# A change to a kernel

A Trainium2 kernel in raw Bass. Each change is traced through the code before it is run; then its result is given, and at the end why.

## The inputs

The reference program's inputs, by name, type and shape:

~~~text
x: float32 [4, 512, 128]
cond_1024: float32 [4, 128]
ctx_1024: float32 [4, 77, 128]
mask_BxS2_bf1: bool [4, 77]
mask_SxS_bk0: bool [512, 512]
L0_xcond_adaLN_W: float32 [128, 1152]
L0_xcond_adaLN_b: float32 [1152]
L0_xcond_norm1_w: float32 [128]
L0_xcond_qkv_W: float32 [128, 384]
L0_xcond_attn_out_W: float32 [128, 128]
L0_xcond_normc_w: float32 [128]
L0_xcond_cq_W: float32 [128, 128]
L0_xcond_ck_W: float32 [128, 128]
L0_xcond_cv_W: float32 [128, 128]
L0_xcond_co_W: float32 [128, 128]
L0_xcond_norm2_w: float32 [128]
L0_xcond_mlp_W1: float32 [128, 512]
L0_xcond_mlp_b1: float32 [512]
L0_xcond_mlp_W2: float32 [512, 128]
L0_xcond_mlp_b2: float32 [128]
L1_xcond_w_ada: float32 [128, 1152]
L1_xcond_b_ada: float32 [1152]
L1_xcond_w_qkv: float32 [128, 384]
L1_xcond_b_qkv: float32 [384]
L1_xcond_w_so: float32 [128, 128]
L1_xcond_b_so: float32 [128]
L1_xcond_w_q: float32 [128, 128]
L1_xcond_b_q: float32 [128]
L1_xcond_w_kv: float32 [128, 256]
L1_xcond_b_kv: float32 [256]
L1_xcond_w_co: float32 [128, 128]
L1_xcond_b_co: float32 [128]
L1_xcond_w_m1: float32 [128, 1024]
L1_xcond_b_m1: float32 [1024]
L1_xcond_w_m2: float32 [512, 128]
L1_xcond_b_m2: float32 [128]
L2_xcond_Wq: float32 [128, 128]
L2_xcond_bq: float32 [128]
L2_xcond_Wkv: float32 [128, 256]
L2_xcond_bkv: float32 [256]
L2_xcond_Wp: float32 [128, 128]
L2_xcond_bp: float32 [128]
L2_xcond_Wss_q: float32 [128, 256]
L2_xcond_bss_q: float32 [256]
L2_xcond_Wss_kv: float32 [128, 256]
L2_xcond_bss_kv: float32 [256]
L3_xcond_ada_w: float32 [128, 768]
L3_xcond_ada_b: float32 [768]
L3_xcond_qkv_w: float32 [128, 384]
L3_xcond_qkv_b: float32 [384]
L3_xcond_self_o_w: float32 [128, 128]
L3_xcond_self_o_b: float32 [128]
L3_xcond_norm2_g: float32 [128]
L3_xcond_norm2_b: float32 [128]
L3_xcond_q_w: float32 [128, 128]
L3_xcond_q_b: float32 [128]
L3_xcond_kv_w: float32 [128, 256]
L3_xcond_kv_b: float32 [256]
L3_xcond_cross_o_w: float32 [128, 128]
L3_xcond_cross_o_b: float32 [128]
L3_xcond_mlp_w1: float32 [128, 512]
L3_xcond_mlp_b1: float32 [512]
L3_xcond_mlp_w2: float32 [512, 128]
L3_xcond_mlp_b2: float32 [128]
~~~

## The kernel

This version passes the check below. Parts that the changes do not touch are left out, as marked.

~~~python
import numpy as np
import concourse.bass as bass
from concourse import mybir
from contextlib import ExitStack
f32, bf16, u8 = mybir.dt.float32, mybir.dt.bfloat16, mybir.dt.uint8
ALU, ACT, AX = mybir.AluOpType, mybir.ActivationFunctionType, mybir.AxisListType
B, L, C, H, D, LC = 4, 512, 128, 16, 8, 77
PT = 128
NT = L // PT
G = 4
ITEMS = B * (H // G)
COMBOS = 6
E2 = 2
ROWS8 = 8
HALF64 = D * ROWS8
MAXR = COMBOS
MAXP = 2
SCALE = float(np.float32(1.0) / np.sqrt(np.float32(D)))
NEG = -float(2 ** 100)
LOW = -3.0e38
SHIFT = 32
WIN = 64
ADA = [("L0_xcond_adaLN_W", 9), ("L1_xcond_w_ada", 9), ("L2_xcond_Wss_q", 2), ("L2_xcond_Wss_kv", 2),
       ("L3_xcond_ada_w", 6)]
WTS = [("L0_xcond_qkv_W", 3), ("L0_xcond_attn_out_W", 1), ("L0_xcond_cq_W", 1), ("L0_xcond_ck_W", 1),
# ... lines 26 to 31 left out
VECS = [("L0_xcond_adaLN_b", 9), ("L0_xcond_norm1_w", 1), ("L0_xcond_normc_w", 1), ("L0_xcond_norm2_w", 1),
# ... lines 33 to 37 left out
GATES = [("L0_xcond_adaLN_b", 2), ("L0_xcond_adaLN_b", 5), ("L0_xcond_adaLN_b", 8), ("L1_xcond_b_ada", 2),
         ("L1_xcond_b_ada", 5), ("L1_xcond_b_ada", 8), ("L3_xcond_ada_b", 2), ("L3_xcond_ada_b", 5)]
ROWS = [("L0_xcond_mlp_b2", 0), ("L1_xcond_b_qkv", 2), ("L1_xcond_b_so", 0), ("L1_xcond_b_kv", 1),
# ... lines 41 to 43 left out
def starts(table):
    at, n = {}, 0
    for name, k in table:
        at[name] = n
        n += k
    return at, n
ADA_AT, N_ADA = starts(ADA)
WTS_AT, N_WTS = starts(WTS)
VEC_AT, N_VEC = starts(VECS)
N_W0 = WTS_AT["L1_xcond_w_qkv"]
PHASES = [
# ... lines 55 to 70 left out
EPS = [1e-5, 1e-5, 1e-5, 1e-6, 1e-6, 1e-6, 1e-5, 1e-6, 1e-6, 1e-6]
LN_KV = 10
SELF, WINDOW, CROSS = "self", "window", "cross"
ATTS = [dict(kind=SELF, mask=True), dict(kind=CROSS, kc=0, mask=True), dict(kind=WINDOW),
        dict(kind=CROSS, kc=1, topk=True), dict(kind=CROSS, kc=2), dict(kind=SELF), dict(kind=CROSS, kc=3)]
CONTEXT = [("L0_xcond_ck_W", 0, "L0_xcond_cv_W", 0, None, None),
# ... lines 77 to 79 left out
BIAS_AT = {e: i for i, e in enumerate(ROWS)}
N_ROWS = len(ROWS)
# ... lines 82 to 86 left out
N = ITEMS * len(ATTS)
NQ = 6
NP = 3
TOPK0 = ITEMS * 3
def full(n):
    return 0 <= n < N and ATTS[n // ITEMS]["KT"] > 1
LOAD_Q = {0: -17, 1: -16}
M_SLOT = [n - (2 if full(n) else 3) for n in range(N)]
for n in range(2, N):
    LOAD_Q[n] = 4 * (M_SLOT[n] - 1)
def att(n):
    return ATTS[n // ITEMS]
def sample(n):
    return n // G % B
def group(n):
    return n % G ^ 1
def running(steps):
    out, total = [], 0
    for k in steps:
        out.append(total)
        total += k
    return out
U0 = running(att(n)["KT"] for n in range(N))
def buffer_total(n, of):
    return sum(of(m) for m in range(n % NQ, n + 1, NQ))
LOADED = [buffer_total(n, lambda m: 16 if att(m)["kind"] == CROSS else 32) for n in range(N)]
MAX_ROWS = [buffer_total(n, lambda m: 64 if att(m)["KT"] > 1 else 0) for n in range(N)]
POST, LN, PROJ, MLP, LATER = {}, {}, {}, {}, {}
Q_FIRST = -30
for k, after in enumerate(([1], [2, 3], [4], [5, 6], [7], [8], [9])):
    for s in range(B):
        last_item = ITEMS * k + G * s + G - 1
        q = 4 * (last_item + 1) + (2 if ATTS[k]["KT"] > 1 else 0)
        for p in after:
            if "post" in PHASES[p]:
                POST[p, s] = q
                q += 3
            LATER[p, s] = 0 if ATTS[k]["KT"] > 1 else 1
            LN[p, s] = q
            q += 5 + LATER[p, s]
            if "mlp" in PHASES[p]:
                MLP[p, s] = q
                q += 8 if PHASES[p]["mlp"][5] else 6
            else:
                PROJ[p, s] = q
for s, q in enumerate((-28, -23, 0, 14)):
    LN[0, s] = q
    LATER[0, s] = 0
    PROJ[0, s] = q + 5
Q_LAST = MLP[9, B - 1] + 8
AT_VEC, AT_MOD0, AT_ROT, AT_MASKS, AT_TURN_MASKS, AT_SCALES, AT_BIAS = -29, -27, -26, -16, -12, 2, 8
MODS_IN = {-15: range(2, 7), -14: range(7, 12), -13: range(12, 17), -7: range(17, 20), -6: range(20, 24),
           -5: range(24, 28)}
AT_MODS = -4
AT_FIRST_ROWS, AT_C_ROWS, AT_MASK_ROWS, AT_KW_ROWS, AT_W1, AT_W2, W2_STEPS = {1: -5, 2: 0, 3: 1}, 3, 6, 16, -7, 6, 8
GATE_AT = [4, 10, 12, 16, 20, 24, 28, 36]
CTX_AT = [4, 22, 30, 38]
CTN_AT = 26
assert len(set(LN.values())) == len(LN)
def in_order(table):
    return sorted(table, key=lambda e: (table[e], e))
POST_NTH = {e: i for i, e in enumerate(in_order(POST))}
LN_NTH = {e: i for i, e in enumerate(in_order(LN))}
MLP_NTH = {e: i for i, e in enumerate(in_order(MLP))}
SIDES = {(p, s, side): (PROJ[p, s] + side, side) for p, s in PROJ
         for side in range(2 if PHASES[p].get("kv") else 1)}
SIDE_NTH = {e: i for i, e in enumerate(in_order(SIDES))}
def at(table, q):
    return [e for e in in_order(table) if table[e] == q]
def after_stats(q, steps):
    return [e for e in in_order(LN) if LN[e] + steps + LATER[e] == q]
def written(p, s, side):
    i = SIDE_NTH[p, s, side]
    return i % NP, 48 * (i // NP + 1)
def chunks(n, r, half):
    out = []
    for m in (n + 2, n + 3):
        if 0 <= m < N and M_SLOT[m] == n:
            if full(m):
                out += [(m, 4 * r + 2 * half), (m, 4 * r + 2 * half + 1)]
            elif r % 2 == 0 and half == 0:
                out += [(m, r), (m, r + 1)]
    return out
def next_scores(n, r, half):
    if full(n):
        m, kt = (n, r + 1) if r < 3 else (n + 1, 0)
        return [(m, kt, half)] if m < N else []
    if not 0 <= n + 1 < N:
        return []
    if full(n + 1):
        return [(n + 1, 0, half)] if r == 3 else []
    return [(n + 1, 0, r // 2)] if r % 2 == 0 and half == 0 else []
def max_turn(n, r, half):
    if r == 0 and half == 1 and full(n + 1):
        return n + 1
    if 0 <= n + 2 < N and not full(n + 2) and (r, half) == ((2, 1) if ATTS[(n + 2) // ITEMS].get("topk") else (1, 0)):
        return n + 2
    return None
def since(eng, sem, count):
    if count > 0:
        eng.wait_ge(sem, count)
STEPS = [(AT_VEC, "cond"), (AT_MOD0, "scale0"), (AT_ROT, "rot"), (AT_MASKS, "mask"), (AT_SCALES, "scales"),
# ... lines 189 to 191 left out
DVES = {name: i + 1 for i, (_, name) in enumerate(sorted(STEPS, key=lambda e: e[0]))}
FILLS = {name: i + 1 for i, name in enumerate(("BRAW", "V", "MP", "ONES", "VC", "HALF"))}
PROJ_OF = {PHASES[p]["att"]: p for p in range(len(PHASES)) if "att" in PHASES[p]}
def build(nc, x, ctx_in, mask_kv, mask_ss, ada, wts, vecs, bias_rows, rope, ident_in, select_in, fixed_in,
          minus_in, out):
    stack = ExitStack()
    with stack:
        def sb(name, shape, dt=f32):
            return stack.enter_context(nc.sbuf_tensor(name, shape, dt))
        def sem(name):
            return stack.enter_context(nc.semaphore(name))
        heads = E2 * G * E2
        scr_shape = (B, E2, G, E2, D, ROWS8, L)
        q_scr = nc.dram_tensor("q_scr", scr_shape, bf16, kind="Internal").ap()
        k_scr = nc.dram_tensor("k_scr", scr_shape, bf16, kind="Internal").ap()
        kw_scr = nc.dram_tensor("kw_scr", scr_shape, bf16, kind="Internal").ap()
        c_scr = nc.dram_tensor("c_scr", (len(CONTEXT), E2, G, E2, D, ROWS8, B * LC), bf16, kind="Internal").ap()
        fixed = fixed_in.bitcast(bf16)
        X = sb("X", [PT, B, NT, C])
        W = sb("W", [C, N_WTS, C])
        COL = sb("COL", [C, N_VEC])
        BRAW = sb("BRAW", [PT, C])
        BPART = sb("BPART", [PT, C], bf16)
        BREST = sb("BREST", [PT, C])
        SELECT = sb("SELECT", [PT, PARTS3 + N_ROWS])
        ROWSEL = sb("ROWSEL", [PT, N_ROWS], bf16)
        BIAS3 = sb("BIAS3", [PT, C], bf16)
        ONES = sb("ONES", [PT, PT])
        GCOL = sb("GCOL", [C, len(GATES), B])
        GATE = sb("GATE", [PT, len(GATES), B, C])
        SCSH = sb("SCSH", [C, 2, 11, B])
        IDF = sb("IDF", [PT, PT])
        IDB = sb("IDB", [PT, PT], bf16)
        IDNEG = sb("IDNEG", [PT, PT], bf16)
        IDX = sb("IDX", [PT, PT], bf16)
        MROW = sb("MROW", [2, B, LC], bf16)
        WROT = sb("WROT", [C, 2, C])
        QS = sb("QS", [PT, NQ, E2, L], bf16)
        KS = sb("KS", [PT, NQ, E2, L], bf16)
        KC = sb("KC", [PT, 2, E2 * G, B * LC], bf16)
        P = sb("P", [PT, 2, G, L])
        UT = sb("UT", [PT, NT, L])
        VW = sb("VW", [PT, (D + 1) * (1 + B * NT * H)])
        VCW = sb("VCW", [LC, (D + 1) * (1 + len(CONTEXT) * B * H)])
        V = VW[:, D + 1:].rearrange("p (b t h d) -> p b t h d", b=B, t=NT, h=H)
        VC = VCW[:, D + 1:].rearrange("p (l b h d) -> p l b h d", l=len(CONTEXT), b=B, h=H)
        OTS = sb("OTS", [PT, 2, L])
        ON = sb("ON", [PT, B, NT, C])
        SHARE = sb("SHARE", [PT, 6144], bf16)
        COS = SHARE[:, 0:1024].bitcast(f32)
        SIN = SHARE[:, 1024:2048].bitcast(f32)
        MASKN = SHARE[:, 2048:4096].rearrange("p (t k) -> p t k", t=NT)
        MASKT = SHARE[:, 4096:6144].rearrange("p (t k) -> p t k", t=NT)
        MASKX = sb("MASKX", [PT, NT, L], bf16)
        REST = SHARE[:, 0:4 * NT * G * LC].rearrange("p (u t h k) -> p u t h k", u=4, t=NT, h=G)
        XN = sb("XN", [PT, 2, NT, C])
        HT = sb("HT", [C, 2, L + SHIFT])
        OT_ = sb("OT_", [C, 2, L])
        TMP = sb("TMP", [PT, NT, C])
        RA = sb("RA", [C, 2, L])
        PARTS = sb("PARTS", [C, NP, PARTS3, L], bf16)
        V8 = sb("V8", [PT, 4, NT, G, 8])
        V8B = sb("V8B", [PT, 2, G, 8])
        TK = sb("TK", [PT, NT, G, LC])
        JUNK = sb("JUNK", [PT, 2, L], bf16)
        MP = sb("MP", [PT, 4, NT, PT], bf16)
        MTS = sb("MTS", [PT, 4, L], bf16)
        MINUS = sb("MINUS", [PT, E2, PT], bf16)
        RC = sb("RC", [PT, 2, NT, G, 2])
        STAT = sb("STAT", [PT, NT, 6])
        MV = sb("MV", [PT, 2, NT, 2])
        RSTD = sb("RSTD", [PT, 2, NT])
        CSTAT = sb("CSTAT", [PT, NT, 6])
        CMV = sb("CMV", [PT, NT, 2])
        CRSTD = sb("CRSTD", [PT, NT])
        VE = sb("VE", [PT, 2, NT])
        HALF = sb("HALF", [PT, NT])
        COND = sb("COND", [C, 3, B])
        MODS = sb("MODS", [C, N_ADA, B])
        PF = P[:, :, :, :].rearrange("p a b c -> p (a b c)")
        ADAW = PF[:, 0:28 * C].rearrange("p (n c) -> p n c", c=C)
        MSKU = PF[:, 28 * C:32 * C].bitcast(u8).rearrange("p (t k) -> p t k", t=NT)
        UF = UT[:, :, :].rearrange("p a b -> p (a b)")
        CTX = UF[0:LC, 0:B * C].rearrange("p (b c) -> p b c", b=B)
        CTN = UF[0:LC, B * C:2 * B * C].rearrange("p (b c) -> p b c", b=B)
        CXT, CZT, CREST = (UF[:, 2 * B * C + i * B * LC:2 * B * C + (i + 1) * B * LC] for i in range(3))
        TKF = TK[:, :, :, :].rearrange("p a b c -> p (a b c)")
        DIAG = TKF[:, 0:2 * B * C].rearrange("p (n b c) -> p n b c", n=2, b=B)
        MKU = TKF[0:2, 2 * B * C:2 * B * C + LC].bitcast(u8)
        VROW = XN[:, 0, 0, :]
        KCF = KC[:, 1, :, :].rearrange("p a b -> p (a b)")
        CPARTS = [KCF[:, i * 3 * B * LC:(i + 1) * 3 * B * LC].rearrange("p (s k) -> p s k", s=3) for i in range(2)]
        a_bank = [stack.enter_context(nc.psum_tensor(f"a_bank{i}", [PT, 512], f32)) for i in range(4)]
        d_bank = [stack.enter_context(nc.psum_tensor(f"d_bank{i}", [PT, 512], f32)) for i in range(3)]
        o_bank = stack.enter_context(nc.psum_tensor("o_bank", [PT, 512], f32))
        a_filled, a_drained, d_filled, d_drained = (
            sem(n) for n in ("a_filled", "a_drained", "d_filled", "d_drained"))
        A_OF, D_OF = {}, {}
        a_seen, d_seen = [0], [0]
        def a_new(what):
            A_OF[what] = len(A_OF)
            return A_OF[what]
        def d_new(what):
            D_OF[what] = len(D_OF)
            return D_OF[what]
        def a_next(what):
            assert A_OF[what] == a_seen[0], (what, A_OF[what], a_seen[0])
            a_seen[0] += 1
            return A_OF[what]
        def d_next(what):
            assert D_OF[what] == d_seen[0], (what, D_OF[what], d_seen[0])
            d_seen[0] += 1
            return D_OF[what]
# ... lines 305 to 308 left out
        rows_fixed = [sem(f"rows_fixed{s}") for s in range(B)]
# ... lines 310 to 312 left out
        filled, cond_exp, set_dve, dve_step, pool_step = (
            sem(n) for n in ("filled", "cond_exp", "set_dve", "dve_step", "pool_step"))
# ... lines 315 to 318 left out
        max_rows = [sem(f"max_rows{b}") for b in range(NQ)]
# ... lines 320 to 328 left out
        def wt(name, chunk=0):
            return W[:, WTS_AT[name] + chunk, :]
        def col(name, chunk=0):
            i = VEC_AT[name] + chunk
            return COL[:, i:i + 1]
        def w_ready(eng, name):
            at_ = WTS_AT[name]
            if at_ < N_W0:
                eng.wait_ge(ld_w0 if at_ < 3 else ld_w1, 16)
            else:
                eng.wait_ge(ld_w2, 16 * W2_STEPS)
        def channels(t):
            return t.rearrange("p g e d s t -> (p g e d) s t")
        def rows_of(t):
            return t.rearrange("p g e d s t -> (p g e) d s t")
        block = stack.enter_context(nc.Block())
        @block.tensor
        def _(pe):
            def key_of(n, h):
                e, pr = h % E2, h // E2
                rows = slice(e * HALF64, e * HALF64 + HALF64)
                it, u = sample(n), group(n)
                if att(n)["kind"] == CROSS:
                    return KC[rows, att(n)["kc"] % 2, pr * G + u, it * LC:it * LC + LC]
                return KS[rows, n % NQ, pr, :]
            def query_of(n, h):
                e, pr = h % E2, h // E2
                return QS[e * HALF64:e * HALF64 + HALF64, n % NQ, pr, :]
# ... lines 357 to 381 left out
            def turn_max(n):
                pe.wait_ge(max_split, n + 1)
                i = a_new(("max", n))
                since(pe, a_drained, i - 3)
                for qt in range(NT):
                    mm = pe.transpose(a_bank[i % 4][:, :].bitcast(bf16)[:, qt * PT:qt * PT + PT],
                                      MP[:, n % 4, qt, :], IDB[:, :])
                mm.then_inc(a_filled, 1)
            def t_scores(n, kt, pr):
                a = att(n)
                kind, KP = a["kind"], a["KP"]
                masked, topk = a.get("mask") and kind == SELF, a.get("topk")
                if kt == 0 and pr == 0:
                    if n == 0:
                        pe.wait_ge(mask_swapped, 32)
                    if kind == SELF:
                        pe.wait_ge(max_rows[n % NQ], MAX_ROWS[n])
                    else:
                        pe.wait_ge(a_drained, A_OF["max", n] + 1)
# ... lines 401 to 443 left out
            def value_of(n, h, t):
                it, head, wide = sample(n), group(n) * G + h, (1 - n % 2) * (D + 1)
                if att(n)["kind"] == CROSS:
                    i, v = (att(n)["kc"] * B + it) * H + head, VCW
                else:
                    i, v = (it * NT + t) * H + head, VW
                return v[:, (i + 1) * (D + 1) - wide:(i + 2) * (D + 1)]
# ... lines 451 to 467 left out
            def turn_out(n):
                pe.wait_ge(ot_copied, n // 2 + 1)
                i = d_new(("out", n))
                since(pe, d_drained, i - 2)
                for qt in range(NT):
                    mm = pe.transpose(d_bank[i % 3][:, qt * PT:qt * PT + PT], OTS[:, n // 2 % 2, qt * PT:qt * PT + PT],
                                      IDF[:, :])
                mm.then_inc(d_filled, 1)
# ... lines 476 to 489 left out
            def turn_on(p, s):
                i = a_new(("on", p, s))
                pe.wait_ge(d_drained, D_OF["out", ITEMS * PHASES[p - 1]["att"] + G * s + G - 1] + 1)
                since(pe, a_drained, i - 3)
                for t in range(NT):
                    mm = pe.transpose(a_bank[i % 4][:, t * PT:t * PT + PT], ON[:, s, t, :], IDF[:, :])
                mm.then_inc(a_filled, 1)
            def bias_to(o, what, tokens, columns):
                sel = ROWSEL[:, BIAS_AT[what]:BIAS_AT[what] + 1].broadcast_to([PT, tokens])
                src = BIAS3[:, None, :].broadcast_to([PT, columns // C, C])
                pe.matmul(o, sel, src, start=True, stop=False)
# ... lines 501 to 513 left out
            def turn_xn(p, s):
                pe.wait_ge(xn_ready, LN_NTH[p, s] + 1)
                i = a_new(("xn", p, s))
                since(pe, a_drained, i - 3)
                for t in range(NT):
                    mm = pe.transpose(a_bank[i % 4][:, t * PT:t * PT + PT], XN[:, LN_NTH[p, s] % 2, t, :], IDF[:, :])
                mm.then_inc(a_filled, 1)
            def h_of(p, s):
                off = SHIFT if PHASES[p].get("roll") else 0
                return HT[:, LN_NTH[p, s] % 2, off:off + L]
            def project(p, s, side):
# ... lines 525 to 527 left out
                if PHASES[p].get("rope"):
                    pe.wait_ge(set_dve, DVES["rot"])
                    for w, what in ((wt(name, side), "side"), (WROT[:, side, :], "rot")):
                        i = d_new((what, p, s, side))
# ... lines 532 to 538 left out
            def project_v(p, s):
                name, bias = PHASES[p]["proj"]
                i = a_new(("v", p, s))
                since(pe, a_drained, i - 3)
                o = a_bank[i % 4]
                if bias:
                    bias_to(o[:, :], (bias, 2), PT, L)
                for t in range(NT):
                    mm = pe.matmul(o[:, t * C:t * C + C], h_of(p, s)[:, t * PT:t * PT + PT], wt(name, 2),
                                   start=not bias, stop=not bias or t == NT - 1)
                mm.then_inc(a_filled, 1)
# ... lines 550 to 580 left out
            def turn_context(src, what):
                i = a_new((what,))
                since(pe, a_drained, i - 3)
                for b in range(B):
                    mm = pe.transpose(a_bank[i % 4][:, b * LC:b * LC + LC], src[:, b, :], IDF[0:LC, 0:LC])
                mm.then_inc(a_filled, 1)
            def context_key(l):
                kw, kc, _, _, _, _ = CONTEXT[l]
                w_ready(pe, kw)
                src = CZT if l == 2 else CXT
                pe.wait_ge(a_drained, A_OF["czt" if l == 2 else "cxt",] + 1)
                i = a_new(("ctx_k", l))
                since(pe, a_drained, i - 3)
                pe.matmul(a_bank[i % 4][:, 0:B * LC], wt(kw, kc), src, start=True, stop=True).then_inc(a_filled, 1)
# ... lines 595 to 607 left out
            def modulation(bank, those):
                for n in those:
                    raw = n < ADA_AT["L1_xcond_w_ada"]
                    mm = pe.matmul(bank[:, n * B:n * B + B], ADAW[:, n, :], COND[:, 0 if raw else 2, :],
                                   start=True, stop=True)
                return mm
            def setup(q):
# ... lines 615 to 622 left out
                if q == AT_MOD0:
                    pe.wait_ge(ld_ada0, 16)
                    pe.wait_ge(set_dve, DVES["cond"])
                    i = d_new(("mod0",))
                    modulation(d_bank[i % 3], range(2)).then_inc(d_filled, 1)
                if q in MODS_IN:
                    pe.wait_ge(ld_ada, 16)
                    modulation(o_bank, MODS_IN[q]).then_inc(mod_done, 1)
                if q == AT_TURN_MASKS:
                    pe.wait_ge(set_dve, DVES["mask"])
                    for kt in range(NT):
                        i = a_new(("mask", kt))
# ... lines 635 to 639 left out
                for n, g in enumerate(GATE_AT):
                    if q == g + 1:
                        pe.wait_ge(filled, FILLS["ONES"])
                        pe.wait_ge(set_dve, DVES[f"diag{n}"])
                        i = a_new(("gate", n))
                        since(pe, a_drained, i - 3)
# ... lines 646 to 650 left out
                if q == CTN_AT + 1:
                    pe.wait_ge(set_dve, DVES["ctxn"])
                    turn_context(CTN, "czt")
                for l, c in enumerate(CTX_AT):
                    if q == c:
                        if l == 1:
                            pe.wait_ge(set_dve, DVES["bias"])
                        context_key(l)
                    if q == c + 1:
# ... lines 660 to 688 left out
                    if PHASES[p]["mlp"][5]:
                        down(p, s, 1)
            for q in range(Q_FIRST, Q_LAST):
                n, r = divmod(q, 4)
                slot(n, r, 0)
                setup(q)
                job(q)
                slot(n, r, 1)
        @block.scalar
        def _(act):
            ACT_ID, ACT_EXP = ACT.Identity, ACT.Exp
            act.preload_act_table(ACT_EXP)
            for f, scr in enumerate((q_scr, k_scr)):
                act.dma_start(rows_of(scr[0])[:, :, MAXR:ROWS8, :],
                              fixed[f][None].broadcast_to([heads, D, MAXP, L])).then_inc(rows_fixed[0], 16)
            def exps(n, kt, pr):
                KP, i = att(n)["KP"], U0[n] + kt
                since(act, pv_done, i - 1)
                for h in (2 * pr, 2 * pr + 1):
                    t = a_next(("t", n, kt, h))
                    act.wait_ge(a_filled, t + 1)
                    act.activation(P[0:KP, i % 2, h, :], a_bank[t % 4][0:KP, :], ACT_EXP, scale=SCALE
                                   ).then_inc(a_drained, 1)
            def copy_max(n):
                i = a_next(("max", n))
                if n >= 4 and att(n - 4)["KT"] > 1:
                    act.wait_ge(max_rows[(n - 4) % NQ], MAX_ROWS[n - 4])
                act.wait_ge(a_filled, i + 1)
                act.activation(MTS[:, n % 4, :], a_bank[i % 4][:, :].bitcast(bf16)[:, 0:L], ACT.Copy
                               ).then_inc(a_drained, 1)
            def copy_out(n):
                act.wait_ge(pv_done, U0[n] + att(n)["KT"])
                if n >= 4:
                    act.wait_ge(d_filled, D_OF["out", n - 4] + 1)
                act.activation(OTS[:, n // 2 % 2, :], o_bank[:, :], ACT.Copy).then_inc(ot_copied, 1)
            def slot(n, r, half):
                if r == 0 and half == 0 and full(n - 1) and n % 2 == 0:
                    copy_out(n - 1)
                for m, kt, pr in next_scores(n, r, half):
                    exps(m, kt, pr)
                m = max_turn(n, r, half)
                if m is not None:
                    copy_max(m)
                if half and r == 1 and 0 <= n < N and not full(n) and n % 2:
                    copy_out(n)
            def copy_on(p, s):
                i = a_next(("on", p, s))
                act.wait_ge(a_filled, i + 1)
                j = POST_NTH[p, s]
                if j >= 2:
                    act.wait_ge(d_filled, D_OF[("post",) + in_order(POST)[j - 2]] + 1)
                o = a_bank[i % 4]
                if PHASES[p - 1].get("roll"):
                    act.activation(OT_[:, j % 2, SHIFT:L], o[:, 0:L - SHIFT], ACT.Copy)
                    act.activation(OT_[:, j % 2, 0:SHIFT], o[:, L - SHIFT:L], ACT.Copy).then_inc(a_drained, 1)
                else:
                    act.activation(OT_[:, j % 2, :], o[:, :], ACT.Copy).then_inc(a_drained, 1)
            def h_free(p, s):
                ph = PHASES[p]
                if "mlp" in ph:
                    if ph["mlp"][5]:
                        act.wait_ge(d_filled, D_OF["up", p, s, NT - 1] + 1)
                    else:
                        act.wait_ge(a_filled, A_OF["up", p, s, NT - 1] + 1)
                elif ph.get("kv"):
                    act.wait_ge(a_filled, A_OF["v", p, s] + 1)
                else:
                    act.wait_ge(a_filled, A_OF["side", p, s, 0] + 1)
            def scaled(p, s):
                ln, j = PHASES[p]["ln"], LN_NTH[p, s]
                sc, sh = SCSH[:, 0, ln, s:s + 1], SCSH[:, 1, ln, s:s + 1]
                i = a_next(("xn", p, s))
                act.wait_ge(a_filled, i + 1)
                act.wait_ge(set_dve, DVES["scale0" if ln == 0 else "scales"])
                if j >= 2:
                    h_free(*in_order(LN)[j - 2])
                if PHASES[p].get("roll"):
                    act.activation(HT[:, j % 2, L:L + SHIFT], a_bank[i % 4][:, 0:SHIFT], ACT_ID, scale=sc, bias=sh)
                act.activation(HT[:, j % 2, 0:L], a_bank[i % 4][:, :], ACT_ID, scale=sc, bias=sh
                               ).then_inc(a_drained, 1)
# ... lines 769 to 784 left out
            def second_part(p, s, side):
                j = SIDE_NTH[p, s, side]
                act.wait_ge(rest1, j + 1)
                act.activation(PARTS[:, j % NP, 1, :], RA[:, j % 2, :], ACT.Copy).then_inc(part2, 1)
            def copy_v(p, s):
                i = a_next(("v", p, s))
                if p == 0 and s == 0:
                    act.wait_ge(filled, FILLS["V"])
                act.wait_ge(a_filled, i + 1)
                act.activation(V[:, s, :, :, 0:D].rearrange("p t h d -> p (t h) d"),
                               a_bank[i % 4][:, :].rearrange("p (h d) -> p h d", d=D), ACT.Copy
                               ).then_inc(a_drained, 1)
            def mlp(p, s):
                w1, b1, _, _, _, glu = PHASES[p]["mlp"]
                j = MLP_NTH[p, s]
                if j:
                    act.wait_ge(d_filled, D_OF[("down",) + in_order(MLP)[j - 1] + (1,)] + 1)
                else:
                    act.wait_ge(set_dve, DVES["part3_3"])
                for c in range(NT):
                    i = a_next(("up", p, s, c))
                    act.wait_ge(a_filled, i + 1)
                    act.activation(UT[:, c, :], a_bank[i % 4][:, :], ACT.Silu if glu else ACT.Gelu_apprx_tanh,
                                   bias=col(b1, c)).then_inc(a_drained, 1)
            def setup(q):
                if q == AT_VEC:
                    i = a_next(("vec",))
                    act.wait_ge(a_filled, i + 1)
                    act.activation(COL[:, :], a_bank[i % 4][:, 0:N_VEC], ACT.Copy).then_inc(a_drained, 1)
                    act.wait_ge(a_drained, i + 1)
                    act.activation(COND[:, 1, :], COL[:, VEC_AT["cond_1024"]:VEC_AT["cond_1024"] + B], ACT_EXP,
                                   scale=-1.0).then_inc(cond_exp, 1)
                if q == AT_MODS:
                    act.wait_ge(mod_done, len(MODS_IN))
                    act.activation(MODS[:, 2:N_ADA, :], o_bank[:, 2 * B:N_ADA * B].rearrange("p (n b) -> p n b", b=B),
                                   ACT.Copy).then_inc(mod_copied, 1)
                if q == AT_TURN_MASKS:
                    for kt in range(NT):
                        i = a_next(("mask", kt))
                        act.wait_ge(a_filled, i + 1)
                        act.activation(MASKT[:, kt, :], a_bank[i % 4][:, :].bitcast(bf16)[:, 0:L], ACT.Copy
                                       ).then_inc(a_drained, 1)
                for n, g in enumerate(GATE_AT):
                    if q == g + 1:
                        i = a_next(("gate", n))
# ... lines 830 to 836 left out
                if q == CTN_AT + 1:
                    i = a_next(("czt",))
                    act.wait_ge(a_filled, i + 1)
                    act.wait_ge(set_dve, DVES["scales"])
                    for b in range(B):
                        mm = act.activation(CZT[:, b * LC:b * LC + LC], a_bank[i % 4][:, b * LC:b * LC + LC], ACT_ID,
                                            scale=SCSH[:, 0, LN_KV, b:b + 1], bias=SCSH[:, 1, LN_KV, b:b + 1])
                    mm.then_inc(a_drained, 1)
                for l, c in enumerate(CTX_AT):
                    kb = CONTEXT[l][4]
                    if q == c:
# ... lines 848 to 850 left out
                        if l >= 1:
                            act.wait_ge(set_dve, DVES[f"part3_{l - 1}"])
                        act.wait_ge(a_filled, i + 1)
                        kw = {"bias": col(kb)} if kb else {}
# ... lines 855 to 865 left out
                    if q == c + 2:
                        act.wait_ge(set_dve, DVES[f"rest_{l}"])
                        act.activation(CPARTS[l % 2][:, 1], CREST, ACT.Copy).then_inc(ctx_part2, 1)
            def job(q):
# ... lines 870 to 881 left out
                for p, s in at(MLP, q):
                    mlp(p, s)
                for p, s in at(PROJ, q - 2):
                    second_part(p, s, 0)
                for p, s in at(PROJ, q - 3):
                    if PHASES[p].get("kv"):
                        second_part(p, s, 1)
# ... lines 889 to 894 left out
        @block.vector
        def _(dve):
            steps = [0]
            def link(i):
                steps[0] += 1
                i.then_inc(dve_step, 1)
                dve.wait_ge(dve_step, steps[0])
            def reduce(n, c):
                a, u = att(n), n % 4
                kind = a["kind"]
                if c == 0:
                    since(dve, max_split, n - 3)
                if a.get("topk"):
                    top16(n, c)
                    return
                i = d_next(("m", n, c))
                dve.wait_ge(d_filled, i + 1)
                ps = d_bank[i % 3]
                if kind == SELF:
                    qt, h = divmod(c, G)
                    o = V8[:, u, qt, h, 0:1]
                    if a.get("mask"):
                        before = (n, c - 2) if c >= 2 else (n - 1, a["CM"] - 2 + c)
                        if before[0] >= 0:
                            dve.wait_ge(d_drained, D_OF[("m",) + before] + 1)
# ... lines 920 to 926 left out
                else:
                    o = V8[:, u, c // 2 * 2:c // 2 * 2 + 2, :, 0].rearrange("p t (r e) -> p t r e", e=E2)
                    mm = dve.tensor_reduce(o[:, :, :, c % 2],
                                           ps[:, :].rearrange("p (t r k) -> p t r k", t=2, r=2)[:, :, :, 0:LC],
                                           AX.X, ALU.max)
                mm.then_inc(d_drained, 1)
            def top16(n, c):
                u, i0 = n % 4, 4 * (n - TOPK0) + c
                i = d_next(("m", n, c))
                ps = d_bank[i % 3][:, :].rearrange("p (h k) -> p h k", h=G)
                if not i0:
                    dve.wait_ge(a_filled, A_OF["gate", len(GATES) - 1] + 1)
                dve.wait_ge(d_filled, i + 1)
                since(dve, rest_marked, i0 - 3)
                for j in range(G):
                    qt, h = c // 2 * 2 + j // 2, j % 2 * 2 + c % 2
                    mm = dve.max(V8[:, u, qt, h, :], ps[:, j, 0:LC])
                mm.then_inc(top_found, 1)
                if i0:
                    dve.wait_ge(d_drained, D_OF["m", n if c else n - 1, (c - 1) % 4] + 1)
                    for j in range(G):
                        mm = dve.max(V8B[:, (c - 1) % 2, j, :], TK[:, (c - 1) % NT, j, :])
                    mm.then_inc(top_found, 1)
                dve.wait_ge(top_found, 2 * i0 + 1)
                for j in range(G):
                    qt, h = c // 2 * 2 + j // 2, j % 2 * 2 + c % 2
                    mm = dve.match_replace(TK[:, c, j, :], V8[:, u, qt, h, :], ps[:, j, 0:LC], LOW)
                mm.then_inc(d_drained, 1)
                if i0:
                    dve.wait_ge(top_found, 2 * i0 + 2)
                    for j in range(G):
                        mm = dve.match_replace(TK[:, (c - 1) % NT, j, :], V8B[:, (c - 1) % 2, j, :],
                                               TK[:, (c - 1) % NT, j, :], LOW)
                    mm.then_inc(top_marked, 1)
                else:
                    dve.sem_inc(top_found, 1)
                if n == TOPK0 + ITEMS - 1 and c == 3:
                    dve.wait_ge(d_drained, i + 1)
                    for j in range(G):
                        mm = dve.max(V8B[:, c % 2, j, :], TK[:, c, j, :])
                    link(mm)
                    for j in range(G):
                        mm = dve.match_replace(TK[:, c, j, :], V8B[:, c % 2, j, :], TK[:, c, j, :], LOW)
                    mm.then_inc(top_marked, 1)
# ... lines 971 to 983 left out
            def slot(n, r, half):
                for m, c in chunks(n, r, half):
                    reduce(m, c)
                if half and r == 3 and 0 <= n < N and not full(n) and n % 2:
                    norm(n)
                if half and r == 1 and full(n - 1) and n % 2 == 0:
                    norm(n - 1)
# ... lines 991 to 1004 left out
            def stats(p, s):
                j = LN_NTH[p, s] % 2
                if p == 0:
                    dve.wait_ge(ld_x[s], 16)
                for t in range(NT):
                    mm = dve.bn_stats(STAT[:, t, :], X[:, s, t, :])
                link(mm)
                for t in range(NT):
                    mm = dve.bn_aggr(MV[:, j, t, :], STAT[:, t, :])
                mm.then_inc(stats_ready, 1)
            def normalise(p, s):
                i = LN_NTH[p, s]
                j = i % 2
                dve.wait_ge(rstd_ready, i + 1)
                if i >= 2:
                    dve.wait_ge(a_filled, A_OF[("xn",) + in_order(LN)[i - 2]] + 1)
                for t in range(NT):
                    mm = dve.tensor_scalar(XN[:, j, t, :], X[:, s, t, :], MV[:, j, t, 0:1], RSTD[:, j, t:t + 1],
                                           ALU.subtract, ALU.mult)
                mm.then_inc(xn_ready, 1)
# ... lines 1025 to 1038 left out
            def rest_one(p, s, side):
                j = SIDE_NTH[p, s, side]
                if PHASES[p].get("rope"):
                    dve.wait_ge(roped_part1, j + 1)
                else:
                    dve.wait_ge(a_drained, A_OF["side", p, s, side] + 1)
                dve.tensor_tensor(RA[:, j % 2, :], RA[:, j % 2, :], PARTS[:, j % NP, 0, :], ALU.subtract
                                  ).then_inc(rest1, 1)
            def third_part(p, s, side):
                j = SIDE_NTH[p, s, side]
                dve.wait_ge(part2, j + 1)
                dve.tensor_tensor(PARTS[:, j % NP, 2, :], RA[:, j % 2, :], PARTS[:, j % NP, 1, :], ALU.subtract
                                  ).then_inc(part3, 1)
            def glu(p, s):
                b1 = PHASES[p]["mlp"][1]
                for c in range(NT):
                    i = d_next(("up", p, s, c))
                    dve.wait_ge(a_drained, A_OF["up", p, s, c] + 1)
                    dve.wait_ge(d_filled, i + 1)
                    dve.scalar_tensor_tensor(out=UT[:, c, :], in0=d_bank[i % 3][:, :], scalar=col(b1, NT + c),
                                             in1=UT[:, c, :], op0=ALU.add, op1=ALU.mult).then_inc(d_drained, 1)
# ... lines 1060 to 1075 left out
            def put(src, kind, ln, ada_name, chunk, bias_name, plus=0.0):
                return dve.tensor_scalar(SCSH[:, kind, ln, :], src[:, ADA_AT[ada_name] + chunk, :],
                                         col(bias_name, chunk), plus, ALU.add, ALU.add)
            def layer0_scale(src, j, w):
                put(src, 1, j, "L0_xcond_adaLN_W", 3 * j, "L0_xcond_adaLN_b")
                link(put(src, 0, j, "L0_xcond_adaLN_W", 3 * j + 1, "L0_xcond_adaLN_b", 1.0))
                return dve.tensor_scalar(SCSH[:, 0, j, :], SCSH[:, 0, j, :], col(w), None, ALU.mult)
# ... lines 1083 to 1105 left out
            def bias_parts():
                dve.wait_ge(ld_bias, 64)
                dve.tensor_copy(ROWSEL[:, :], SELECT[:, PARTS3:PARTS3 + N_ROWS])
                link(dve.tensor_copy(BPART[:, :], BRAW[:, :]))
                link(dve.tensor_tensor(BREST[:, :], BRAW[:, :], BPART[:, :], ALU.subtract))
                link(dve.tensor_scalar(BRAW[:, :], BPART[:, :], SELECT[:, 0:1], None, ALU.mult))
                link(dve.tensor_copy(BPART[:, :], BREST[:, :]))
                link(dve.tensor_tensor(BREST[:, :], BREST[:, :], BPART[:, :], ALU.subtract))
                link(dve.scalar_tensor_tensor(out=BRAW[:, :], in0=BPART[:, :], scalar=SELECT[:, 1:2], in1=BRAW[:, :],
                                              op0=ALU.mult, op1=ALU.add))
                dve.scalar_tensor_tensor(out=BIAS3[:, :], in0=BREST[:, :], scalar=SELECT[:, 2:3], in1=BRAW[:, :],
                                         op0=ALU.mult, op1=ALU.add).then_inc(set_dve, 1)
            def diag(n):
                if n >= 2:
                    dve.wait_ge(a_filled, A_OF["gate", n - 2] + 1)
                dve.tensor_tensor(DIAG[:, n % 2, :, :], IDF[:, None, :].broadcast_to([C, B, C]),
                                  GCOL[:, n, :][:, :, None].broadcast_to([C, B, C]), ALU.mult).then_inc(set_dve, 1)
            def context_stats():
                for b in range(B):
                    mm = dve.bn_stats(CSTAT[0:LC, b, :], CTX[:, b, :])
                link(mm)
                for b in range(B):
                    mm = dve.bn_aggr(CMV[0:LC, b, :], CSTAT[0:LC, b, :])
                mm.then_inc(set_dve, 1)
            def normalise_context():
                dve.wait_ge(ctx_rstd, 1)
                for b in range(B):
                    mm = dve.tensor_scalar(CTN[:, b, :], CTX[:, b, :], CMV[0:LC, b, 0:1], CRSTD[0:LC, b:b + 1],
                                           ALU.subtract, ALU.mult)
                mm.then_inc(set_dve, 1)
            def setup(q):
                if q == AT_VEC:
# ... lines 1138 to 1146 left out
                    link(dve.reciprocal(COND[:, 1, :], COND[:, 1, :]))
                    dve.tensor_tensor(COND[:, 2, :], cond, COND[:, 1, :], ALU.mult).then_inc(set_dve, 1)
                if q == AT_MOD0:
                    i = d_next(("mod0",))
                    dve.wait_ge(d_filled, i + 1)
                    layer0_scale(d_bank[i % 3][:, 0:128].rearrange("p (n b) -> p n b", b=B), 0, "L0_xcond_norm1_w"
                                 ).then_inc(set_dve, 1)
                    dve.sem_inc(d_drained, 1)
                if q == AT_ROT:
                    dve.wait_ge(ld_w0, 16)
                    for j in range(2):
# ... lines 1158 to 1160 left out
                        mm = dve.tensor_copy(o[:, :, D // 2:D], w[:, :, 0:D // 2])
                    mm.then_inc(set_dve, 1)
                if q == AT_MASKS:
                    dve.wait_ge(ld_mask, 32)
                    dve.tensor_scalar(MROW[:, :, :].rearrange("p b k -> p (b k)"), MKU, -NEG, NEG, ALU.mult, ALU.add)
                    dve.tensor_scalar(MASKN, MSKU, -NEG, NEG, ALU.mult, ALU.add).then_inc(set_dve, 1)
                if q == AT_SCALES:
                    scales()
# ... lines 1169 to 1177 left out
                for l, c in enumerate(CTX_AT):
                    if q == c + 1:
                        dve.wait_ge(a_drained, A_OF["ctx_k", l] + 1)
                        dve.tensor_tensor(CREST, CREST, CPARTS[l % 2][:, 0], ALU.subtract).then_inc(set_dve, 1)
                    if q == c + 3:
                        dve.wait_ge(ctx_part2, l + 1)
                        dve.tensor_tensor(CPARTS[l % 2][:, 2], CREST, CPARTS[l % 2][:, 1], ALU.subtract
                                          ).then_inc(set_dve, 1)
            def job(q):
                for p, s in at(POST, q - 2):
# ... lines 1188 to 1226 left out
        def _(pool):
            def fill(tile, value):
                pool.memset(tile, value).then_inc(filled, 1)
# ... lines 1230 to 1236 left out
            def link(i):
                steps[0] += 1
                i.then_inc(pool_step, 1)
                pool.wait_ge(pool_step, steps[0])
            def mark(n, c):
                u = n % 4
                if c == 0:
                    pool.wait_ge(a_filled, A_OF["t", n - 4, att(n - 4)["KT"] - 1, G - 1] + 1)
                pool.wait_ge(top_marked, 4 * (n - TOPK0) + c + 1)
                pool.tensor_scalar(REST[:, u, c, :, :], TK[:, c, :, :], LOW, None, ALU.is_gt).then_inc(rest_marked, 1)
# ... lines 1247 to 1273 left out
            def inverse_root(var, dst, tmp, half, eps):
                link(pool.tensor_scalar(tmp, var, eps, None, ALU.add))
                return pool.tensor_tensor(dst, tmp, half, ALU.pow)
            def job(q):
                if q == CTN_AT - 3:
                    pool.wait_ge(set_dve, DVES["cstat"])
                    inverse_root(CMV[0:LC, :, 1], CRSTD[0:LC, :], VE[0:LC, 0, :], HALF[0:LC, :], 1e-5
                                 ).then_inc(ctx_rstd, 1)
                for p, s in at(LN, q):
                    i = LN_NTH[p, s]
                    pool.wait_ge(stats_ready, i + 1)
                    since(pool, xn_ready, i - 1)
                    inverse_root(MV[:, i % 2, :, 1], RSTD[:, i % 2, :], VE[:, 1, :], HALF[:, :], EPS[p]
                                 ).then_inc(rstd_ready, 1)
# ... lines 1288 to 1292 left out
        def _(sp):
# ... lines 1294 to 1307 left out
            for i in range(PARTS3):
                sp.dma_start(BRAW[i * N_ROWS:(i + 1) * N_ROWS, :], bias_rows).then_inc(ld_bias, 16)
            def first_rows(scr, f):
                return sp.dma_start(rows_of(scr)[:, :, MAXR:ROWS8, :],
                                    fixed[f][None].broadcast_to([heads, D, MAXP, L]))
            RUNS = {0: [(0, 3, None), (3, 2, None), (5, 1, None)],
                    1: [(0, 3, 0), (3, 2, 1), (5, 1, 2)]}
            def write_parts(p, s, side):
                j = SIDE_NTH[p, s, side]
                dst = (kw_scr if PHASES[p].get("roll") else k_scr) if side else q_scr
                sp.wait_ge(part3, j + 1)
                for first, n, one in RUNS[side]:
                    src = PARTS[:, j % NP, 0:n, :] if one is None else PARTS[:, j % NP, one:one + 1, :].broadcast_to(
                        [C, n, L])
                    sp.dma_start(channels(dst[s])[:, first:first + n, :], src).then_inc(parts_written[j % NP], 16)
            def load(n):
# ... lines 1324 to 1327 left out
                if u == 0:
                    b, count = written(p, s, 0)
                    sp.wait_ge(parts_written[b], count)
                    if k == 0:
                        sp.wait_ge(rows_fixed[s], 32)
                    if kind == WINDOW and s == 0:
                        sp.wait_ge(kw_fixed, 16 * B)
                sp.dma_start(QS[:, n % NQ, :, :], q_scr[s, :, group(n)].rearrange("p e d s t -> (e d s) p t")
                             ).then_inc(loaded[n % NQ], 16)
                if kind != CROSS:
                    if u == 0:
                        b, count = written(p, s, 1)
                        sp.wait_ge(parts_written[b], count)
                    scr = kw_scr if kind == WINDOW else k_scr
                    sp.dma_start(KS[:, n % NQ, :, :], scr[s, :, group(n)].rearrange("p e d s t -> (e d s) p t")
                                 ).then_inc(loaded[n % NQ], 16)
            def max_to_q(n):
                sp.wait_ge(a_drained, A_OF["max", n] + 1)
                for e in range(E2):
                    for pr in range(E2):
                        i = e * HALF64 + pr * MAXP
                        sp.dma_start(QS[e * HALF64 + MAXR:e * HALF64 + ROWS8, n % NQ, pr, :], MTS[i:i + MAXP, n % 4, :]
                                     ).then_inc(max_rows[n % NQ], 16)
            def keys(l):
                sp.dma_start(KC[:, l % 2, :, :], c_scr[l].rearrange("p g e d s k -> (e d s) (p g) k")
                             ).then_inc(kc_loaded[l], 16)
            def setup(q):
                for s in range(1, B):
                    if q == AT_FIRST_ROWS[s]:
                        for f, scr in enumerate((q_scr, k_scr)):
                            first_rows(scr[s], f).then_inc(rows_fixed[s], 16)
                if AT_KW_ROWS <= q < AT_KW_ROWS + B:
                    first_rows(kw_scr[q - AT_KW_ROWS], 2).then_inc(kw_fixed, 16)
# ... lines 1361 to 1368 left out
                if q == AT_C_ROWS:
                    sp.dma_start(c_scr.rearrange("l p g e d s t -> (l p g e) d s t")[:, :, MAXR:ROWS8, :],
                                 fixed[1][None, :, :, 0:B * LC].broadcast_to(
                                     [len(CONTEXT) * heads, D, MAXP, B * LC])).then_inc(crows_fixed, 16)
                if q == AT_TURN_MASKS + 1:
                    sp.wait_ge(a_drained, A_OF["mask", NT - 1] + 1)
                    for e in range(E2):
                        sp.dma_start(MASKX[e * HALF64:e * HALF64 + HALF64, :, :],
                                     MASKT[(1 - e) * HALF64:(1 - e) * HALF64 + HALF64, :, :]
                                     ).then_inc(mask_swapped, 16)
                if q == AT_MASK_ROWS:
                    sp.wait_ge(crows_fixed, 16)
                    sp.wait_ge(set_dve, DVES["mask"])
                    sp.dma_start(rows_of(c_scr[0])[:, 1, MAXR:ROWS8, :].rearrange("n r k -> r n k"),
                                 MROW[:, :, :].rearrange("r b k -> r (b k)")[:, None, :].broadcast_to(
                                     [2, E2 * G * E2, B * LC])).then_inc(mask_rows, 16)
                for l, c in enumerate(CTX_AT):
                    if q == c + 4:
                        sp.wait_ge(set_dve, DVES[f"part3_{l}"])
                        for first, n, one in RUNS[1]:
                            sp.dma_start(channels(c_scr[l])[:, first:first + n, :],
# ... lines 1390 to 1404 left out
            def job(q):
                for p, s in at(PROJ, q - 4):
                    write_parts(p, s, 0)
                for p, s in at(PROJ, q - 5):
                    if PHASES[p].get("kv"):
                        write_parts(p, s, 1)
# ... lines 1411 to 1423 left out
def by_pairs(w):
    order = [g * G + p * E2 + e for p in range(E2) for g in range(G) for e in range(E2)]
    return w.reshape(w.shape[:-1] + (H, D))[..., order, :].reshape(w.shape)
PAIRED = {"L0_xcond_qkv_W": 2, "L0_xcond_cq_W": 1, "L0_xcond_ck_W": 1, "L1_xcond_w_qkv": 2, "L1_xcond_w_q": 1,
# ... lines 1428 to 1430 left out
OUTPUTS = [ph["post"][0] for ph in PHASES if "post" in ph]
def bits(x):
    return (np.asarray(x, np.float32).view(np.uint32) >> 16).astype(np.uint16)
def kernel(**inputs):
# ... lines 1435 to 1437 left out
    def chunked(name, n):
        w = np.array(inputs[name])
        for i in range(PAIRED.get(name, 0)):
            w[..., i * C:(i + 1) * C] = by_pairs(w[..., i * C:(i + 1) * C])
        if name in OUTPUTS:
            w = w.reshape(2, 2, G, D, C).transpose(0, 2, 1, 3, 4).reshape(C, C)
        return w.reshape(C, n, C) if w.shape[0] == C else w.reshape(n, C, C).transpose(1, 0, 2)
    def vec(name, chunk):
        return np.asarray(inputs[name]).reshape(-1, C)[chunk]
    def vec_rows(name):
        v = np.array(inputs[name]).reshape(-1, C)
        for i in range(PAIRED.get(name, 0)):
            v[i] = by_pairs(v[i])
        return v
# ... lines 1452 to 1455 left out
    table = [np.tile(fn(angle).astype(np.float32).T, (H, 2)) for fn in (np.cos, np.sin)]
    odd = (np.arange(L) // WIN % 2).astype(np.float32)
    fixed = np.zeros((3, D, MAXP, L), np.float32)
    fixed[0, 1] = [1 - odd, odd]
    fixed[1:, 0] = -1
    fixed[2, 1] = [NEG * odd, NEG * (1 - odd)]
# ... lines 1462 to 1466 left out
    for pr in range(E2):
# ... lines 1468 to 1483 left out
    args = [nc.dram_tensor(k, v.shape, mybir.dt.from_np(v.dtype), kind="ExternalInput").ap()
            for k, v in arrays.items()]
    o = nc.dram_tensor("out_0", (B, L, C), f32, kind="ExternalOutput").ap()
# ... lines 1487 to 1489 left out
~~~

## The check

Each version is built for the chip and then run in the instruction-level simulator with its race detector on. The run must end, and the outputs must be finite and agree with the reference within bounds. A version can fail by a data race, a semaphore race, a deadlock, NaN or inf, wrong values, a read of memory that it has not written, or a refusal by the build. The simulator fills memory that was never written with NaN and refuses most reads of bytes that still belong to an earlier tile.

## Change 1, to the kernel above

~~~diff
--- before.py
+++ after.py
@@ -129,15 +129,15 @@
                 q += 8 if PHASES[p]["mlp"][5] else 6
             else:
                 PROJ[p, s] = q
-for s, q in enumerate((-28, -23, 0, 14)):
+for s, (q, later) in enumerate(((-28, 0), (-24, 14), (0, 0), (14, 0))):
     LN[0, s] = q
-    LATER[0, s] = 0
-    PROJ[0, s] = q + 5
+    LATER[0, s] = later
+    PROJ[0, s] = q + 5 + later
 Q_LAST = MLP[9, B - 1] + 8
-AT_VEC, AT_MOD0, AT_ROT, AT_MASKS, AT_TURN_MASKS, AT_SCALES, AT_BIAS = -29, -27, -26, -16, -12, 2, 8
-MODS_IN = {-15: range(2, 7), -14: range(7, 12), -13: range(12, 17), -7: range(17, 20), -6: range(20, 24),
-           -5: range(24, 28)}
-AT_MODS = -4
+AT_VEC, AT_MOD0, AT_ROT, AT_MASKS, AT_TURN_MASKS, AT_SCALES, AT_BIAS = -29, -27, -26, -18, -7, 2, 8
+MODS_IN = {-18: range(2, 7), -17: range(7, 11), -16: range(11, 15), -15: range(15, 19), -14: range(19, 24),
+           -13: range(24, 28)}
+AT_MODS = -12
 AT_FIRST_ROWS, AT_C_ROWS, AT_MASK_ROWS, AT_KW_ROWS, AT_W1, AT_W2, W2_STEPS = {1: -5, 2: 0, 3: 1}, 3, 6, 16, -7, 6, 8
 GATE_AT = [4, 10, 12, 16, 20, 24, 28, 36]
 CTX_AT = [4, 22, 30, 38]
@@ -154,7 +154,7 @@
 def at(table, q):
     return [e for e in in_order(table) if table[e] == q]
 def after_stats(q, steps):
-    return [e for e in in_order(LN) if LN[e] + steps + LATER[e] == q]
+    return [e for e in in_order(LN) if LN[e] + steps + (LATER[e] if e != (0, 1) or steps > 1 else 0) == q]
 def written(p, s, side):
     i = SIDE_NTH[p, s, side]
     return i % NP, 48 * (i // NP + 1)
@@ -698,9 +698,6 @@
         def _(act):
             ACT_ID, ACT_EXP = ACT.Identity, ACT.Exp
             act.preload_act_table(ACT_EXP)
-            for f, scr in enumerate((q_scr, k_scr)):
-                act.dma_start(rows_of(scr[0])[:, :, MAXR:ROWS8, :],
-                              fixed[f][None].broadcast_to([heads, D, MAXP, L])).then_inc(rows_fixed[0], 16)
             def exps(n, kt, pr):
                 KP, i = att(n)["KP"], U0[n] + kt
                 since(act, pv_done, i - 1)
@@ -716,6 +713,12 @@
                 act.wait_ge(a_filled, i + 1)
                 act.activation(MTS[:, n % 4, :], a_bank[i % 4][:, :].bitcast(bf16)[:, 0:L], ACT.Copy
                                ).then_inc(a_drained, 1)
+                if n == 0:
+                    act.wait_ge(a_drained, i + 1)
+                    for pr in range(E2):
+                        j = HALF64 + pr * MAXP
+                        act.dma_start(QS[HALF64 + MAXR:HALF64 + ROWS8, n, pr, :], MTS[j:j + MAXP, n, :]
+                                      ).then_inc(max_rows[n], 16)
             def copy_out(n):
                 act.wait_ge(pv_done, U0[n] + att(n)["KT"])
                 if n >= 4:
@@ -814,6 +817,9 @@
                     act.wait_ge(a_drained, i + 1)
                     act.activation(COND[:, 1, :], COL[:, VEC_AT["cond_1024"]:VEC_AT["cond_1024"] + B], ACT_EXP,
                                    scale=-1.0).then_inc(cond_exp, 1)
+                    for f, scr in enumerate((q_scr, k_scr)):
+                        act.dma_start(rows_of(scr[0])[:, :, MAXR:ROWS8, :],
+                                      fixed[f][None].broadcast_to([heads, D, MAXP, L])).then_inc(rows_fixed[0], 16)
                 if q == AT_MODS:
                     act.wait_ge(mod_done, len(MODS_IN))
                     act.activation(MODS[:, 2:N_ADA, :], o_bank[:, 2 * B:N_ADA * B].rearrange("p (n b) -> p n b", b=B),
@@ -1343,7 +1349,7 @@
                                  ).then_inc(loaded[n % NQ], 16)
             def max_to_q(n):
                 sp.wait_ge(a_drained, A_OF["max", n] + 1)
-                for e in range(E2):
+                for e in range(E2 if n else 1):
                     for pr in range(E2):
                         i = e * HALF64 + pr * MAXP
                         sp.dma_start(QS[e * HALF64 + MAXR:e * HALF64 + ROWS8, n % NQ, pr, :], MTS[i:i + MAXP, n % 4, :]
~~~

### Trace

1. Hunks in order.
   - `LN[0,1]` goes from -23 to -24, `LATER[0,1]` becomes 14, and `PROJ[0,1]` goes from -18 to -5. This touches XN, HT, PARTS, RA and the A/D bank orders.
   - `AT_MASKS` goes -16 to -18, `AT_TURN_MASKS` -12 to -7, `MODS_IN` is regrouped at -18..-13, and `AT_MODS` goes -4 to -12. These touch P (ADAW, MSKU), o_bank, MASKN and MASKT.
   - `after_stats` exempts (0,1) from the delay when `steps` is 1.
   - ACT loses two start DMAs to rows 6:8 of q_scr/k_scr. They come back after the AT_VEC exponential, on `rows_fixed[0]`.
   - `copy_max(0)` gains two ACT DMAs into QS, and `max_to_q(0)` keeps only e=0. Semaphore: `max_rows[0]`.

2. Orders in the tables. LN begins (0,0) -28, (0,1) -24, (0,2) 0, (0,3) 14, so LN_NTH is unchanged and the uniqueness assert holds. SIDES: (0,0) at -23/-22, (0,1) at -5/-4, (0,2) at 5/6. SIDE_NTH 2 and 3 still belong to (0,1), so `written` keeps its counts.

3. Does the data of sample 1 reach item 4 in time? SP calls `write_parts(0,1,0)` at -5+4 = -1 and side 1 at 0. M_SLOT[4] = 2, so LOAD_Q[4] = 4. Writes come before the load in SP order, and load waits for `parts_written` explicitly. `rows_fixed[1]` DMAs are issued at -5. No cycle shows here.

4. LayerNorm buffers held longer. XN[:,1] and HT[:,1] belong to (0,1). The next user of XN[:,1] is (0,3), whose `normalise` waits for `A_OF["xn",0,1]`; `scaled(0,3)` calls `h_free(0,1)`, which waits for `A_OF["v",0,1]`. VROW is XN[:,0,0,:], the other half. Pool's `since(pool, xn_ready, i - 1)` asks 1 at i=2, which (0,1) supplies. MV and RSTD alternate by the same parity. Closed by those waits.

5. Modulation. The ranges 2-7, 7-11, 11-15, 15-19, 19-24, 24-28 cover 2..27 once. There are six entries, so `act.wait_ge(mod_done, len(MODS_IN))` still asks 6. Matmuls write o_bank columns n*4..n*4+3, with start=True each and no accumulation between groups, so cleared bits cost nothing. ACT copies at -12, before any PV. ADAW lies in P[0:3584]; the first `exps(0,0,·)` is at q=-1 and waits for `a_filled` from PE matmuls issued after the modulation. The Trainium skill says in its TensorE page that matmuls complete in program order, so that closes. The wait `ld_ada` is for a load whose issue is not printed.

6. Moved fixed rows. ACT issues both DMAs after `cond_exp`; load of item 0 does `sp.wait_ge(rows_fixed[s], 32)` at q=-17. ACT's AT_VEC waits only for the vector transpose and for its own COL copy, so it gets there. Rows 6:8 are disjoint from rows 0:6 written by `write_parts`.

7. The new ACT DMAs for n=0. ACT copies MTS[:,0,:], then `act.wait_ge(a_drained, i + 1)`, then starts. For pr=0,1, j=64,66; destination rows 70:72 of QS[:,0,pr], source MTS[64:66] and MTS[66:68]. These equal the old e=1 transfers. Total increments: SP 2×16 + ACT 2×16 = 64 = MAX_ROWS[0], and the waiters ask for the full 64, so different arrival orders do not matter. Could the QS load still be landing? PE scored item 0 from QS before `turn_max(0)`, which ACT saw through `a_filled`. MTS slot 0 is rewritten at n=4 after `max_rows[0]` ≥ 64. An ACT-queue DMA SBUF to SBUF is legal. Closed.

8. A-bank order around the masks. PE and ACT both handle masks in `setup(-7)`; max 0 is at q=-4, half 1. The delayed "xn" of (0,1) falls near -8..-6 in job. Printed setups of both engines place gates in the same step, and `a_next` asserts equality. PE's job steps for `turn_xn` and ACT's for `scaled` are left out; equality cannot be counted further.

9. Mask dependency for the transposed scores. PE `t_scores(0,0,0)` is at q=-1 and waits for `mask_swapped` 32. SP issues those at -6 after `A_OF["mask",3]+1`. SP steps -17 and -16 (loads) come earlier, and nothing printed makes mask turning wait for later work. No deadlock.

10. Mask dependency for the maxima. M_SLOT[0] = -2, so `reduce(0,0)` runs at q=-8. The masked branch has a JUNK-like ring (waiting for chunk c-2) and its operation is left out; MASKN is its likely operand. MASKN is written by DVE at -18. Formerly PE waited `set_dve` ≥ mask at -12, before the scores at -8, so `d_filled` implied the mask was complete. Now PE's printed mask wait is at -7, after the first scores. DVE is also relieved of the (0,1) `rest_one`/`third_part` work which stood between. Is a wait left? The Trainium skill's VectorE page says a same-engine read after write needs a semaphore. Whether `m_scores` or `reduce` itself waits for `DVES["mask"]` is in the left-out lines, so this stays open rather than proved.

11. Correction to step 10: if `third_part(0,0,1)` comes after setup(-18) on DVE, its `part3` increment reaches SP, the loads and then PE, which would cover the mask too. Its step is left out. By the context pattern (c+3 for the third part) it would be -22+3 = -19, one step too early, so that cover is doubtful.

12. PARTS and RA for (0,1) at -5 run among m-scores of items 0 and 1. The same interleaving is met for (0,2) at 5, guarded by `D_OF`/`A_OF` indices rather than by steps. Bank claims follow the table order and so adapt.

13. Weighing. Every printed count and buffer closes. The riskiest new access is the ACT-side write of QS rows 70:72, closed by `act.wait_ge(a_filled, i + 1)`, with its source in MTS closed by `act.wait_ge(a_drained, i + 1)`. The one open place is MASKN on DVE, where a transitive wait was moved after the first use; if no unseen wait stands there, a data race would be reported first. The printed lines prove no fault, so a narrow pass is forecast.

Verdict before the run: it passes the check (chance of passing: 57 in 100).

### Result

The version failed with a data race.

~~~text
RaceCondition: Single-core race (core 0)
READ(SHARE) without proper synchronization with prior op WRITE(SHARE) which is DVE instruction #51, but this READ is only synchronized with DVE instructions through #49.
Prior Instruction I-12674 : DVE TensorScalarPtr out=[dt.bfloat16@SHARE_set+2048:[[6144, 128], [1, 2048]]] in=[dt.uint8@P_set+14336:[[16384, 128], [1, 2048]], 1267650600228229400000000000000, -1267650600228229400000000000000] op0=AluOpType.mult reverse0=False op1=AluOpType.add reverse1=False apply_transpose=False is_tensor_scalar_addr=False is_scalar_tensor_tensor=False is_tensor_tensor_scan=False negate_second_output=False  update:S[set_dve]++1
Current Instruction I-12676 : DVE TENSOR_TENSOR_REDUCE_ADD_MAX wait:S[d_filled]>=6 out=[dt.bfloat16@JUNK_set:[[1024, 128], [1, 512]], dt.float32@V8_set:[[512, 128], [1, 1]]] in=[dt.float32@d_bank2_set:[[512, 128], [1, 512]], dt.bfloat16@SHARE_set+2048:[[6144, 128], [1, 512]], -300000000000000000000000000000000000000, 1] isa_opcode=174 verify=True op_name=TENSOR_TENSOR_REDUCE_ADD_MAX rd1_en=True subdim=0 shape=CustomDveShape.TTSS imm2=0.0 row=1 perf_max=0 stateful=False 
~~~

## Trying a fix

Step 10 found it: I-12674 (DVE #51) writes MASKN, SHARE from 2048; I-12676, `reduce(0, 0)`, reads it beside d_bank2 while synchronised only through #49. Its `d_filled>=6` no longer implies the mask, because the change put `AT_TURN_MASKS` at -7. The first masked chunk needs its own wait.

~~~diff
--- before.py
+++ after.py
@@ -921,4 +921,6 @@
                     o = V8[:, u, qt, h, 0:1]
                     if a.get("mask"):
+                        if n == 0 and c == 0:
+                            dve.wait_ge(set_dve, DVES["mask"])
                         before = (n, c - 2) if c >= 2 else (n - 1, a["CM"] - 2 + c)
                         if before[0] >= 0:
~~~

The increment waited for sits on the MASKN write itself, issued at -18, ten steps before this chunk, so the wait cannot deadlock. Later masked chunks follow it on DVE, and later `set_dve` increments are ordered after it. No count changes. The remaining risk is a second fault in the moved sample 1 work or in the moved ACT transfers, whose readers are partly left out; the printed waits there close. Chance of passing: 85 in 100.

The patched version passed the check.

The run confirms that one DVE wait on the mask's own increment removes the race, and that the rest of change 1 passes as a whole; the patched version was not run on a chip. The patch cures the fault and takes back no line of the change. The wait is for earlier work of DVE itself, so it adds no order between engines. No other printed place needs mending.

## Why change 1 failed

The message reports a DVE read with no synchronisation to an earlier DVE write. The Trainium skill's VectorE page gives the rule: the DRAIN does not make a same-engine read after write safe. Before the change, PE's `pe.wait_ge(set_dve, DVES["mask"])` at -12 came ahead of these scores, whose step is likely near -8 but is left out, so the score's completion carried the mask's. The ring wait gives no cover at c = 0, because `before[0]` is negative.

Harm on a chip is unclear. That page measured staleness in the last ≈32 columns of the prior write, and one intervening DVE op removed it. This read takes the first 512 of 2048 columns.

The trace in hindsight. Step 10 found the pair, the moved PE wait and the rule, then left it "open rather than proved"; step 13 turned that into a pass. That rested on a possible wait in `reduce` or `m_scores` that the earlier kernel did not need. The old order, -12 before -8, already explained the earlier pass without such a wait. The patched version passes with just that wait added.

The DVE work of (0,1) that step 10 saw removed may have been a second cover, but its steps are left out. Step 11 counted the third part at -19, before the mask write at -18. On that count the cover is absent, yet the step only called it doubtful.

Step 4 has a false detail. At i = 2, `since(pool, xn_ready, i - 1)` asks for 1, and sample 0's normalise supplies it, not (0,1). The conclusion there does not depend on this.

Step 7 closed the new ACT DMAs, and neither run reported a fault in them.

To carry over. When a step constant moves a wait on one engine, list every consumer on other engines that relied on it through a later semaphore, and compare their steps with the new one. A DVE write followed by a DVE read counts among these pairs.
